# A change to a kernel

A Trainium2 kernel in raw Bass. Each change is traced through the code before it is run; then its result is given, and at the end why.

## The inputs

The reference program's inputs, by name, type and shape:

~~~text
x: float32 [625, 768]
src: int32 [10000]
dst: int32 [10000]
edge_type_34: int32 [10000]
edge_type_8: int32 [10000]
L0_gnn_W1: float32 [8, 768, 768]
L0_gnn_root1: float32 [768, 768]
L0_gnn_b1: float32 [768]
L0_gnn_W2: float32 [8, 768, 768]
L0_gnn_root2: float32 [768, 768]
L0_gnn_b2: float32 [768]
L1_gnn_W_rel: float32 [34, 768, 768]
L1_gnn_W_root: float32 [768, 768]
L1_gnn_b_rgcn: float32 [768]
L1_gnn_W_gcn: float32 [768, 768]
L1_gnn_b_gcn: float32 [768]
L2_gnn_W1: float32 [768, 768]
L2_gnn_a_src1: float32 [8, 96]
L2_gnn_a_dst1: float32 [8, 96]
L2_gnn_b1: float32 [768]
L2_gnn_W2: float32 [768, 768]
L2_gnn_a_src2: float32 [1, 768]
L2_gnn_a_dst2: float32 [1, 768]
L2_gnn_b2: float32 [768]
L3_gnn_W: float32 [64, 64]
L3_gnn_attn_l: float32 [1, 12, 64]
L3_gnn_attn_r: float32 [1, 12, 64]
L3_gnn_W_res: float32 [64, 64]
~~~

## The kernel

This version passes the check below. Parts that the changes do not touch are left out, as marked.

~~~python
from contextlib import ExitStack
import concourse.bass as bass
from concourse import mybir
ALU = mybir.AluOpType
ACT = mybir.ActivationFunctionType
AX = mybir.AxisListType
F32 = mybir.dt.float32
F32R = mybir.dt.float32r
F16 = mybir.dt.float16
I32 = mybir.dt.int32
P = 128
N, D, E = 625, 768, 10000
NG = -(-N // P)
NP = NG * P
LAST = N - (NG - 1) * P
KT = D // P
HALF = D // 2
EP, EC = 125, 80
# ... lines 19 to 21 left out
H3, C3 = 12, 64
# ... lines 23 to 30 left out
CW = NP // 2
EPS = 1e-5
ds = bass.ds
def gnn_kernel(nc, a, out):
    ctx = ExitStack()
    with ctx:
        def sb(name, shape, dt=F32):
            return ctx.enter_context(nc.sbuf_tensor(name, shape, dt))
        def sem(name):
            return ctx.enter_context(nc.semaphore(name))
        x = sb("x", [P, NG, D])
        h = sb("h", [P, NG, D])
        hT_hi = sb("hT_hi", [P, KT, NP], F32R)
        hT_lo = sb("hT_lo", [P, KT, NP], F32R)
# ... lines 45 to 63 stand in the diff
        rad = counts[:].rearrange("p a g n -> p (a g n)").bitcast(F16)
        RC = 10
        oh_lo = rad[:, 0:2 * RC * P].rearrange("p (b c n) -> p b c n", b=2, c=RC)
# ... lines 67 to 74 left out
        has, rank, key, urow = (ctw[:, NP * i:NP * (i + 1)] for i in range(4))
        ov_f = ctw[0:1, NP * 4:NP * 4 + 4 * TO * R1].rearrange("p (a b) -> p a b", a=4)
# ... lines 77 to 103 left out
        rs = edge([EP, NG])
# ... lines 105 to 140 left out
        ident = sb("ident", [P, P])
        iota = sb("iota", [P, P + 2])
        iota16 = sb("iota16", [P, NP + 1], F16)
        z16 = sb("z16", [P, 512], F16)
        bst = sb("bst", [P, NG, 2, 6])
        mv = sb("mv", [P, NG, 2])
        var = sb("var", [P, NG])
        std = sb("std", [P, NG])
# ... lines 149 to 158 stand in the diff
        bd_lo = sb("bd_lo", [P, 2, P], F32R)
        w64 = arena[0:64, 9088:9344].rearrange("p (k n) -> p k n", k=2)
        ps = ctx.enter_context(nc.psum_tensor("ps", [P, 8, 512], F32))
        psf = ps[:].rearrange("p b n -> p (b n)")
        U = nc.dram_tensor("U", [R1 * NP, D], F32, kind="Internal").ap()
        UMAIN = R1 * TO * P
# ... lines 165 to 179 stand in the diff
        u_st = [sem(f"u_st{g}") for g in range(NG)]
        hc_in = [sem("hc_in0"), sem("hc_in1")]
        vw_in = [sem("vw_in0"), sem("vw_in1")]
# ... lines 183 to 192 stand in the diff
        Q_G1, Q_G2 = Q_GCN + 2, Q_GCN + 4
        Q_END = Q_G2 + 2
        Q_REL = Q_L1 + 2
        S_REL = NG * Q_REL
# ... lines 197 to 202 stand in the diff
            return list(range(stride * i // n, stride * (i + 1) // n))
        def lists_at(k, j=None, i=None):
            if i is None:
# ... lines 206 to 209 left out
        assert ZN * ZR >= UMAIN - R0 * NP
# ... lines 211 to 216 left out
        def sums(c0, g=None):
            if g is None:
                return ps[:, 0:NG, :] if c0 == 0 else psf[:, 512 * NG:512 * NG + 256 * NG].rearrange("p (g n) -> p g n", g=NG)
            return psf[:, ds(512 * g, 512)] if c0 == 0 else psf[:, ds(512 * NG + 256 * g, 256)]
        @block.sync
        def _(sp):
# ... lines 223 to 230 left out
            def load(it, o, src):
                sp.wait_ge(S["w_lo"], o + 2 * it + 1)
# ... lines 233 to 237 left out
            def store(it, o, r, hf):
                for g in range(NG):
                    sp.wait_ge(S["evac"], 5 * (o + 2 * it) + g + 3)
                    sp.dma_start(U[ds(r * NP + g * P, P), hf * HALF:(hf + 1) * HALF], ust[:, g, :]).then_inc(u_st[g], 16)
            def phase(Wr, root, o, nr, after):
                def pair(it):
                    for j in range(2):
                        load(it, o + 2 + j, rel(Wr, it + 1, j))
                        store(it, o + j, it, j)
                        f = 2 * it + j + (0 if o == Q_C1 else ZN // 2)
                        sp.dma_start(U[ds(f * ZR + R0 * NP, ZR), :].rearrange("r (c n) -> (r c) n", n=256).rearrange("(t p) n -> p t n", p=96),
                                     z16[0:96].bitcast(F32).unsqueeze(1).to_broadcast([96, ZR * D // 256 // 96, 256])
                                     ).then_inc(S["u_zero"], 16)
# ... lines 251 to 257 left out
                if o == Q_C2:
# ... lines 259 to 261 left out
                    sp.dma_start(urow_d.rearrange("(r n) o -> r (n o)", n=NP), urow).then_inc(S["urow_st"], 16)
# ... lines 263 to 303 left out
            sp.wait_ge(S["w_lo"], Q_REL + 2 * R1 + 2)
            sp.wait_ge(S["ov_ok"], 1)
            n_ov = sp.value_load(ov[0:1, 0, NV:NV + 1], min_val=0, max_val=NV)
            def further_w(c):
                r = sp.value_load(ov[0:1, 0, ds(c, 1)], min_val=0, max_val=R1 - 1)
# ... lines 309 to 317 left out
                load(0, Q_G1 + k, halves(a["L2_gnn_W1"], k))
            def spread(row, j, buf, done):
                sp.dma_start(buf[:, j, :], row.rearrange("o n -> (o n)").partition_broadcast(P)).then_inc(done, 16)
# ... lines 321 to 351 stand in the diff
            for k, past in enumerate(("elu_m", "elu_e")):
                sp.wait_ge(S[past], 1)
                load(0, Q_G2 + k, halves(a["L2_gnn_W2"], k))
# ... lines 355 to 360 left out
            sp.wait_ge(S["x_ok"], 1)
# ... lines 362 to 365 left out
        def _(pool):
            pool.memset(x[:, NG - 1, :], 0.0).then_inc(S["consts"], 1)
            pool.memset(ident[:], 0.0).then_inc(S["consts"], 1)
# ... lines 369 to 383 left out
            pool.iota(iota16[:], [[1, NP + 1]], base=0, channel_multiplier=0, allow_small_or_imprecise_dtypes=True).then_inc(S["consts"], 1)
            pool.iota(iota128[:], [[P, EC]], base=0, channel_multiplier=0, allow_small_or_imprecise_dtypes=True).then_inc(S["consts"], 1)
            def indices(table, it, j, k):
                pool.tensor_copy(ixb[:, j:j + GB], ix[:, table, ds(GU * it + j, GB)]).then_inc(S["pool_idx"], 1)
                pool.wait_ge(S["pool_idx"], NT // GB * k + 2 * it + j // GB + 1)
                pool.sem_inc(S["pool_nop"], 1)
# ... lines 390 to 409 left out
            def urow_out(it, j):
                pool.wait_ge(k_in[j], 16 * GB * it + 16 * GB * (NT // GU + 1))
                pool.tensor_copy(ix[:, 3, ds(GU * it + GB * j, GB)], urow_g[:, GB * j:GB * (j + 1)]).then_inc(S["urow_ok"], 1)
            def lookup(it, first):
                for j in range(2):
                    indices(1, it, GB * j, 1)
                    if not (first and j == 0):
                        pool.wait_ge(S["urow_ok"], 2 * it + j - 1 + 1)
                        pool.sem_inc(S["pool_nop"], 1)
# ... lines 419 to 425 left out
            pool.sem_inc(S["urow_ok"], 1)
# ... lines 427 to 438 left out
            with pool.Fori(0, R1 // 2) as it:
                for j in range(2):
                    pool.wait_ge(S["hc_tp"], 6 * it + 3 * j + 3)
                    pool.tensor_copy(lixb[:, j, :], lidx[:, ds(2 * TC * it + TC * j, TC)]).then_inc(S["lix_ok"], 1)
                    pool.wait_ge(S["lix_ok"], 2 * it + j + 1)
                    pool.sem_inc(S["pool_nop"], 1)
# ... lines 445 to 462 left out
        def _(act):
            cp, rl = ACT.Copy, ACT.Relu
            def split(it, o):
                act.wait_ge(w_in[o % 2], 16 * (it + o // 2 + 1))
                act.wait_ge(S["steps"], 5 * (o + 2 * it) + 5)
                act.activation(w_hi[:, o % 2], raw[:, o % 2], cp).then_inc(S["w_hi"], 1)
# ... lines 469 to 478 left out
            def transpose(k, fn):
                for kt in range(KT):
                    act.wait_ge(S["hT_tp"], KT * k + kt + 1)
                    b = 2 * (kt % 2)
                    act.activation(hT_hi[:, kt, :], psf[:, 512 * b:512 * b + NP], fn).then_inc(S["hT_hi"], 1)
            def phase(o, nr, st):
                def pair(it, first=False):
                    for j in range(2):
                        split(it, o + j + 1)
                        for g in range(NG):
                            evac(it, o + j, g, ust[:, g, :], None if first and j == 0 else 16 * (st + 2 * it + j))
# ... lines 490 to 499 left out
            def hc_part(it, j, i):
                act.wait_ge(S["hc_tp"], 6 * it + 3 * j + i + 7)
                act.activation(hc[j][0][:, 2 * i:2 * i + 2, :], ps[:, 7, :].rearrange("p (k n) -> p k n", k=2), rl).then_inc(S["hc_hi"], 1)
            def relations(o, st):
# ... lines 504 to 509 left out
                def pair(it, last):
                    for rr in range(2):
                        for j in range(2):
                            end = last and rr == 1
                            if not (end and j == 1):
                                act.wait_ge(w_in[1 - j], 16 * (2 * it + rr + j + Q_REL // 2 + 1))
                                act.wait_ge(S["steps"], S_REL + 4 * TC * it + TC * (2 * rr + j) + 10)
                                act.activation(w_hi[:, 1 - j], raw[:, 1 - j], cp).then_inc(S["w_hi"], 1)
                            for g in range(TC):
                                k = TC * (2 * rr + j) + g
                                act.wait_ge(S["steps"], S_REL + 4 * TC * it + k + 11)
                                act.wait_ge(u_st[TC * j + g], 16 * (2 * it + rr + st))
                                act.activation(ust[:, TC * j + g, :], ps[:, g, 0:HALF], cp).then_inc(S["evac"], 1)
                                if TC * j + g < 3 and not end:
                                    hc_part(it + rr, 1 - rr, TC * j + g)
# ... lines 525 to 532 left out
                act.sem_inc(S["evac"], S_SKIP)
            def further():
# ... lines 535 to 538 left out
                def tile(c):
                    for j in range(2):
                        act.wait_ge(vw_in[j], 16 * c + 16)
                        act.activation(w_hi[:, j], raw[:, j], cp).then_inc(S["v_hi"], 1)
                        if j == 0:
                            for i in range(2):
                                act.wait_ge(S["hc_tp"], 3 * R1 + 6 + 2 * c + i + 1)
                                act.activation(hv_hi[:, 3 * i:3 * i + 3, :], ps[:, 2 + i, 0:HALF].rearrange("p (k n) -> p k n", n=P),
                                               rl).then_inc(S["hc_hi"], 1)
                    r = act.value_load(ov[0:1, 0, ds(c, 1)], min_val=0, max_val=R1 - 1)
                    k = act.value_load(ov[0:1, 1, ds(c, 1)], min_val=0, max_val=TO - 1)
                    for j in range(2):
                        act.wait_ge(S["v_mm"], 2 * c + j + 1)
                        act.wait_ge(v_st[j], 16 * c + 16)
                        act.activation(ust[:, j, :], ps[:, j, 0:HALF], cp).then_inc(S["v_ev"], 1)
                    for j in range(2):
                        act.wait_ge(S["v_ev"], 2 * c + j + 1)
                        act.dma_start(U[ds(r * (TO * P) + k * P, P), j * HALF:(j + 1) * HALF], ust[:, j, :]).then_inc(v_st[j], 16)
# ... lines 557 to 559 left out
            act.sem_inc(S["evac"], 2)
            for j in range(2):
                act.sem_inc(v_st[j], 16)
# ... lines 563 to 572 left out
            for s in range(NG):
                act.wait_ge(S["ct_tp"], s + 1)
                b = 4 + 2 * (s % 2)
                act.activation(CT[:, s, :], psf[:, 512 * b:512 * b + NP], cp).then_inc(S["ct_cp"], 1)
            act.wait_ge(S["deg_ok"], 1)
            act.activation(std[:], deg[:], ACT.Sqrt).then_inc(S["deg_sq"], 1)
            transpose(3, cp)
            def dense(q, dst):
                for k in range(2):
                    if q + k + 1 < Q_SPLIT[q]:
                        split(0, q + k + 1)
                    for g in range(NG):
                        evac(0, q + k, g, dst(g, k), None)
            dense(Q_GCN, lambda g, k: R[:, g, k * HALF:(k + 1) * HALF])
            ln(2)
            transpose(4, rl)
# ... lines 589 to 626 stand in the diff
                if H == 1:
                    heads(0, NG, True)
                else:
# ... lines 630 to 635 stand in the diff
            tiles_(0, lambda b, t: pt[:, b, :])
            for k in range(2):
                act.wait_ge(S["elu_m"], k + 1)
                c = slice(k * HALF, (k + 1) * HALF)
                act.activation(R[:, :, c], R[:, :, c], ACT.Exp).then_inc(S["elu_e"], 1)
# ... lines 641 to 646 stand in the diff
            ln(3)
            transpose(6, rl)
            for i in range(2 * NG):
                g = i % NG
                act.wait_ge(S["ft_mm"], i + 1)
                src = psf[:, FT_BANK[i % 3] * 512:FT_BANK[i % 3] * 512 + D]
                if i < NG:
                    act.activation(R[:, g, :].rearrange("p (h c) -> p h c", c=C3 + 1)[:, :, 0:C3],
                                   src.rearrange("p (h c) -> p h c", c=C3), cp).then_inc(S["ft_ev"], 1)
                else:
                    act.activation(h[:, g, :], src, cp).then_inc(S["ft_ev"], 1)
# ... lines 658 to 663 left out
        def _(dve):
            n_chain = [0]
            def link(ins):
                n_chain[0] += 1
                ins.then_inc(S["chain"], 1)
                dve.wait_ge(S["chain"], n_chain[0])
# ... lines 670 to 673 left out
            def ln(i, groups=range(NG)):
# ... lines 675 to 683 left out
                for g in range(NG):
                    dve.tensor_scalar(h[:, g, :], x[:, g, :], mv[:, g, 0:1], rstd[:, g:g + 1],
                                      ALU.subtract, ALU.mult).then_inc(S["ln_h"], 1)
            def transpose(k, relu):
                for kt in range(KT):
                    dve.wait_ge(S["hT_hi"], KT * k + kt + 1)
                    b = 2 * (kt % 2)
                    src, hi = psf[:, 512 * b:512 * b + NP], hT_hi[:, kt, :].bitcast(F32)
                    if relu:
                        dve.scalar_tensor_tensor(hT_lo[:, kt, :], src, 0.0, hi, ALU.max, ALU.subtract).then_inc(S["hT_lo"], 1)
                    else:
                        dve.tensor_tensor(hT_lo[:, kt, :], src, hi, ALU.subtract).then_inc(S["hT_lo"], 1)
            def split(it, o):
                dve.wait_ge(S["w_hi"], o + 2 * it + 1)
                dve.tensor_tensor(w_lo[:, o % 2], raw[:, o % 2], w_hi[:, o % 2].bitcast(F32), ALU.subtract).then_inc(S["w_lo"], 1)
            def sort(between):
# ... lines 700 to 708 left out
                dve.tensor_copy(rs[:], pre[:, :, EC - 1]).then_inc(S["srt_rs"], 1)
# ... lines 710 to 732 left out
                for s in range(EC // RC):
# ... lines 734 to 744 left out
                    dve.tensor_tensor(val_hi[0:EP, b], oh_hi[0:EP].unsqueeze(2).to_broadcast([EP, RC, 4, NT]),
                                      vals[:, c0:c0 + RC, :].unsqueeze(3).to_broadcast([EP, RC, 4, NT]), ALU.mult).then_inc(S["srt_rhs"], 1)
# ... lines 747 to 839 left out
            def bias(o, v, j):
# ... lines 841 to 845 left out
            def relations(o, v, stride, side):
# ... lines 847 to 855 left out
                def pair(it, sides, last=False):
                    for rr in range(2):
                        for j in range(2):
                            end = last and rr == 1
                            if not (end and j == 1):
                                dve.wait_ge(S["w_hi"], Q_REL + 4 * it + 2 * rr + j + 2)
                                dve.tensor_tensor(w_lo[:, 1 - j], raw[:, 1 - j], w_hi[:, 1 - j].bitcast(F32), ALU.subtract).then_inc(S["w_lo"], 1)
                            for g in range(TC):
                                if TC * j + g < 3 and not end:
                                    hc_part(it + rr, 1 - rr, TC * j + g)
                                if sides:
                                    for t in sides_at(stride, TC * (2 * rr + j) + g, 4 * TC):
                                        if not (isinstance(it, int) and stride * it + t + LEAD >= NT):
                                            side(it, stride, t + LEAD)
# ... lines 870 to 897 left out
            def phase(o, nr, v, stride=0, side=None):
# ... lines 899 to 901 left out
                def pair(it, sides):
                    for j in range(2):
                        split(it, o + j + 1)
                        if sides:
                            for i in range(5 * j, 5 * j + 5):
                                for t in sides_at(stride, i):
                                    ahead(it, t)
# ... lines 909 to 955 left out
                bias(o + 2 * nr, v, 1).then_inc(S["vec_ok"], 1)
                dve.wait_ge(S["vec_ok"], v + 1)
            def counts_out(part):
                dve.wait_ge(S["c_pe"], NT * (part + 1) + 2)
# ... lines 960 to 969 left out
            dve.sem_inc(S["w_lo"], 2)
            dve.sem_inc(S["w_done"], 2)
            dve.sem_inc(S["hc_lo"], 1)
            dve.sem_inc(S["v_lo"], 2)
# ... lines 974 to 986 left out
            dve.sem_inc(S["bd_ok"], 1)
# ... lines 988 to 1004 left out
            dve.sem_inc(S["deg_ok"], 1)
            dve.wait_ge(S["ct_tp"], NG)
            dve.tensor_scalar(C, C, 0.0, NEG, ALU.is_equal, ALU.mult)
            dve.wait_ge(S["deg_sq"], 1)
# ... lines 1009 to 1014 left out
            dve.tensor_tensor(x[:], x[:], vec[:, 1, :].unsqueeze(1).to_broadcast([P, NG, D]), ALU.add).then_inc(S["vec_ok"], 1)
            dve.wait_ge(S["vec_ok"], 4)
            dve.wait_ge(S["evac"], 5 * (Q_GCN + 2) + 2)
            for g in range(NG):
                dve.tensor_scalar(R[:, g, 0:D], R[:, g, 0:D], dinv[:, g:g + 1], None, ALU.mult).then_inc(S["gcn_y"], 1)
            for i in range(2 * NG):
                j, cols = i // 2, slice((i % 2) * HALF, (i % 2 + 1) * HALF)
                if j and i % 2 == 0:
                    dve.wait_ge(S["gcn_ev"], i)
                    stats(j - 1)
                dve.wait_ge(S["gcn_mm"], i + 1)
                ins = dve.scalar_tensor_tensor(x[:, j, cols], ps[:, 2 + i % 2, 0:HALF], dinv[:, j:j + 1], x[:, j, cols], ALU.mult, ALU.add)
                ins.then_inc(S["gcn_ev"], 1)
            dve.wait_ge(S["gcn_ev"], 2 * NG)
# ... lines 1029 to 1031 left out
            link(dve.tensor_scalar(h[:, :, 0:NP], CT, 0.0, NEG, ALU.is_equal, ALU.mult))
            dve.tensor_scalar(CT, CT, 1.0, None, ALU.max).then_inc(S["ln_c"], 1)
            split(0, Q_G1 + 1)
            dve.wait_ge(S["ln_cc"], 1)
            dve.tensor_tensor(CT, CT, h[:, :, 0:NP], ALU.add).then_inc(S["ct_ln"], 1)
            def heads_of(n, g):
                H, c = HEADS[n]
                return R[:, g, 0:H * (c + 1)].rearrange("p (h c) -> p h c", c=c + 1) if H > 1 else R[:, g, 0:c].unsqueeze(1)
            def scores(n, v, parts):
                H, c = HEADS[n]
                for k in range(2):
                    dve.wait_ge(v_in[(v + k) % 2], 16 * ((v + k) // 2 + 1))
                for g, h0, h1, done, value in parts:
                    dve.wait_ge(done, value)
                    t = [arena[:, 2560 + 1280 * k:2560 + 1280 * k + (h1 - h0) * c].rearrange("p (h c) -> p h c", c=c) for k in range(2)]
                    for k in range(2):
                        ins = dve.tensor_tensor(t[k], heads_of(n, g)[:, h0:h1, 0:c],
# ... lines 1049 to 1101 stand in the diff
                hd = 2 * it + j
                base = steps * hd
                o = ps[:, 6 + j, 0:NG * (c + 1)].rearrange("p (g c) -> p g c", c=c + 1)
                dve.wait_ge(s["o_mm"], 5 * hd + 7)
                dve.tensor_scalar(rz[:, j, :].unsqueeze(2), o[:, :, c:c + 1], 1e-16, None, ALU.add if n == 0 else ALU.max).then_inc(s["o_r"], 1)
                dve.wait_ge(s["o_r"], base + 1)
                dve.reciprocal(rz[:, j, :], rz[:, j, :]).then_inc(s["o_r"], 1)
                dve.wait_ge(s["o_r"], base + 2)
                put(hd, o[:, :, 0:c], rz[:, j, :].unsqueeze(2).to_broadcast([P, NG, c]), s, base)
            def all_heads(n, put, steps, beside=None):
# ... lines 1112 to 1127 stand in the diff
                with dve.Fori(1, H // 2 - 1) as it:
                    pair(it, False, False)
                pair(H // 2 - 1, False, True)
# ... lines 1131 to 1138 stand in the diff
            def elu_parts(k):
                c = slice(k * HALF, (k + 1) * HALF)
                if k == 0:
                    dve.wait_ge(v_in[0], 64)
                dve.wait_ge(A[0]["o_ev"], H2 // 2 * (k + 1) + 2)
                dve.sem_inc(S["dve_nop"], 1)
                link(dve.tensor_tensor(h[:, :, c], h[:, :, c], vec[:, 0, c].unsqueeze(1).to_broadcast([P, NG, HALF]), ALU.add))
                dve.tensor_scalar(R[:, :, c], h[:, :, c], 0.0, None, ALU.min).then_inc(S["elu_m"], 1)
                dve.wait_ge(S["elu_m"], k + 1)
                link(dve.tensor_scalar(h[:, :, c], h[:, :, c], 0.0, None, ALU.max))
            def elu(k):
# ... lines 1150 to 1155 stand in the diff
            dve.sem_inc(S["vec_ok"], 1)
            for k in range(2):
                elu(k)
            dve.wait_ge(S["elu_v"], 2)
            dve.memset(R[:, :, D:D + 1], 1.0).then_inc(S["bd_ok"], 1)
            transpose(5, False)
            split(0, Q_G2)
# ... lines 1163 to 1174 stand in the diff
            for g in range(NG):
                b = 4 + 2 * (g % 2)
                if g:
                    dve.wait_ge(A[1]["o_ev"], g)
                    stats(g - 1)
                dve.wait_ge(A[1]["o_mm"], g + 1)
                link(dve.tensor_scalar(rz[:, 0, g:g + 1], ps[:, b + 1, HALF:HALF + 1], 1e-16, None, ALU.add))
                link(dve.reciprocal(rz[:, 0, g:g + 1], rz[:, 0, g:g + 1]))
                for k in range(2):
                    cols = slice(k * HALF, (k + 1) * HALF)
                    ins = dve.scalar_tensor_tensor(x[:, g, cols], ps[:, b + k, 0:HALF], rz[:, 0, g:g + 1], x[:, g, cols], ALU.mult, ALU.add)
                ins.then_inc(A[1]["o_ev"], 1)
            dve.wait_ge(A[1]["o_ev"], NG)
# ... lines 1188 to 1191 left out
            def residual(hd, o, r, s, base):
                t = kinv[:]
                cols = ds(hd * C3, C3)
                dve.tensor_tensor(t, o, r, ALU.mult).then_inc(s["o_r"], 1)
                dve.wait_ge(s["o_r"], base + 3)
                dve.tensor_tensor(t, t, h[:, :, cols], ALU.add).then_inc(s["o_r"], 1)
                dve.wait_ge(s["o_r"], base + 4)
                dve.scalar_tensor_tensor(x[:, :, cols], t, 0.0, x[:, :, cols], ALU.max, ALU.add).then_inc(s["o_ev"], 1)
                dve.wait_ge(s["o_ev"], hd + 3)
            all_heads(2, residual, 4)
            dve.sem_inc(S["x_ok"], 1)
        @block.tensor
        def _(pe):
            def transpose(k, half_done=None):
                for kt in range(KT):
                    b = 2 * (kt % 2)
                    if half_done is not None and kt % (KT // 2) == 0:
                        pe.wait_ge(half_done, kt // (KT // 2) + 1)
                    if kt >= 2:
                        pe.wait_ge(S["hT_lo"], KT * k + kt - 1)
                    for g in range(NG):
                        ins = pe.transpose(psf[:, 512 * b + P * g:512 * b + P * (g + 1)], h[:, g, P * kt:P * (kt + 1)], ident[:])
                    ins.then_inc(S["hT_tp"], 1)
            def step(it, o, g):
                s = 5 * (o + 2 * it) + g
                if g == 0:
                    pe.wait_ge(S["w_lo"], o + 2 * it + 3)
                pe.wait_ge(S["evac"], s + 1)
                acc = ps[:, (o + g) % 2, 0:HALF]
                product(acc, (hT_hi, hT_lo), o % 2, slice(P * g, P * (g + 1))).then_inc(S["steps"], 1)
# ... lines 1222 to 1235 left out
            def c_side(part):
                def side(it, stride, o):
                    t = o + stride * it
                    g = group(it, stride, o)
                    pe.wait_ge(S["c_oh"], NT * part + t + 1)
# ... lines 1241 to 1244 left out
                    pe.matmul(bank(g, CW), oh_d[:, b, :], oh_s[:, b, 0:CW], start=False, stop=True, skip_group_check=True).then_inc(S["c_pe"], 1)
# ... lines 1246 to 1272 left out
            def phase(o, nr, stride=0, side=None):
                def pair(it, sides):
                    for j in range(2):
                        for g in range(NG):
                            step(it, o + j, g)
                            if sides:
                                for t in sides_at(stride, 5 * j + g):
                                    if not (isinstance(it, int) and stride * it + t >= NT):
                                        side(it, stride, t)
# ... lines 1282 to 1342 left out
            def relations(stride, side):
# ... lines 1344 to 1359 left out
                def pair(it, sides, last=False):
                    for rr in range(2):
                        for j in range(2):
                            for g in range(TC):
                                k = TC * (2 * rr + j) + g
                                if g == 0:
                                    pe.wait_ge(S["w_lo"], Q_REL + 4 * it + 2 * rr + j + 3)
                                if j + g == 0:
                                    pe.wait_ge(S["hc_lo"], 6 * it + 3 * rr + 4)
                                pe.wait_ge(S["evac"], S_REL + 4 * TC * it + k + 1)
                                product(ps[:, g, 0:HALF], hc[rr], j, slice(P * g, P * (g + 1))).then_inc(S["steps"], 1)
                                if TC * j + g < 3 and not (last and rr == 1):
                                    hc_part(it + rr, 1 - rr, TC * j + g)
                                if sides:
                                    for t in sides_at(stride, k, 4 * TC):
                                        side(it, stride, t)
# ... lines 1376 to 1382 left out
                pe.sem_inc(S["steps"], S_SKIP)
            def further():
                pe.wait_ge(S["evac"], 5 * Q_GCN + 2)
                n_ov = pe.value_load(ov[0:1, 0, NV:NV + 1], min_val=0, max_val=NV)
                def tile(c):
# ... lines 1388 to 1398 left out
                    for j in range(2):
                        pe.wait_ge(S["v_lo"], 2 * c + j + 3)
                        product(ps[:, j, 0:HALF], (hv_hi, hv_lo), j, slice(0, P)).then_inc(S["v_mm"], 1)
                each_further(pe, n_ov, tile)
                pe.wait_ge(S["v_ev"], n_ov * 2)
            pe.sem_inc(S["l_pe"], 2)
            pe.sem_inc(S["hc_tp"], 6)
            pe.sem_inc(S["steps"], 10)
            pe.sem_inc(S["c_pe"], 2)
            pe.sem_inc(S["agg_pe"], GB)
# ... lines 1409 to 1417 left out
            pe.matmul(ps[:, 6, 0:NG], ones[0:EP, :], rs[:], start=True, stop=True).then_inc(S["srt_ps"], 1)
# ... lines 1419 to 1436 left out
            for s in range(NG):
                if s >= 2:
                    pe.wait_ge(S["ct_cp"], s - 1)
# ... lines 1440 to 1442 left out
                ins.then_inc(S["ct_tp"], 1)
# ... lines 1444 to 1448 left out
            pe.wait_ge(S["gcn_y"], NG)
            pe.wait_ge(S["ct_cp"], NG)
            for i in range(2 * NG):
                j, cols = i // 2, slice((i % 2) * HALF, (i % 2 + 1) * HALF)
                if i >= 2:
                    pe.wait_ge(S["gcn_ev"], i - 1)
                acc = ps[:, 2 + i % 2, 0:HALF]
                for s in range(NG):
                    pe.matmul(acc, CT[:, s, P * j:P * (j + 1)], R[:, s, cols], start=(s == 0), stop=False)
                pe.matmul(acc, ident[:], R[:, j, cols], start=False, stop=True).then_inc(S["gcn_mm"], 1)
# ... lines 1459 to 1462 left out
                for g in range(NG):
                    step(0, Q_G1 + k, g)
            def rows(n):
# ... lines 1466 to 1488 stand in the diff
                    pe.wait_ge(s["p_ok"], k + 11)
                    for g in range(NG):
                        ins = pe.matmul(ps[:, 6 + j, (c + 1) * g:(c + 1) * (g + 1)], pt[:, b, P * g:P * (g + 1)],
                                        R[:, t, ds((2 * it + j) * (c + 1), c + 1)], start=False, stop=True, skip_group_check=True)
                    ins.then_inc(s["o_mm"], 1)
# ... lines 1494 to 1505 stand in the diff
            for j in range(2):
                head_rows(0, 0, j)
            tiles_(0)
            transpose(5, S["elu_v"])
            pe.wait_ge(S["hT_lo"], 6 * KT)
            for k in range(2):
                for g in range(NG):
# ... lines 1513 to 1518 stand in the diff
                if g >= 2:
                    pe.wait_ge(A[1]["o_ev"], g - 1)
                for k, (c0, c1) in enumerate(((0, HALF), (HALF, D + 1))):
# ... lines 1522 to 1524 left out
                ins.then_inc(A[1]["o_mm"], 1)
# ... lines 1526 to 1560 left out
~~~

## The check

Each version is built for the chip and then run in the instruction-level simulator with its race detector on. The run must end, and the outputs must be finite and agree with the reference within bounds. A version can fail by a data race, a semaphore race, a deadlock, NaN or inf, wrong values, a read of memory that it has not written, or a refusal by the build. The simulator fills memory that was never written with NaN and refuses most reads of bytes that still belong to an earlier tile.

## Change 1, to the kernel above

~~~diff
--- before.py
+++ after.py
@@ -45,19 +45,24 @@
         w_hi = sb("w_hi", [P, 2, KT, HALF], F32R)
         w_lo = sb("w_lo", [P, 2, KT, HALF], F32R)
         R = sb("R", [P, NG, 780])
+        with nc.sbuf_tensor("arena_head", [P, 1280], F32):
+            with nc.sbuf_tensor("mrow", [P, 2, NP], F32R) as mrow:
+                pass
         arena = sb("arena", [P, 6528 + GB * D])
         raw = arena[:, 0:4608].rearrange("p (b k n) -> p b k n", b=2, k=KT)
         ust = arena[:, 4608:6528].rearrange("p (g n) -> p g n", g=NG)
         gat = arena[:, 6528:6528 + GB * D].rearrange("p (b n) -> p b n", b=GB)
         rowS = arena[:, 0:1280].rearrange("p (b n) -> p b n", b=2)
-        rowM = arena[:, 1280:2560].rearrange("p (b n) -> p b n", b=2)
         zt = arena[:, 2560:5760].rearrange("p (b n) -> p b n", b=NG)
         pt = arena[:, 5760:7040].rearrange("p (b n) -> p b n", b=2)
-        alT = arena[0:H3, 7680:8320]
-        rowZ = arena[:, 8320:9600].rearrange("p (b n) -> p b n", b=2)
+        alT = arena[0:2 * H3, 7680:8320]
+        rowD = arena[:, 8320:9600].rearrange("p (b n) -> p b n", b=2)
         mx_scr = [arena[:, o:o + NP] for o in (7040, 9600, 10240)]
-        hrow = arena[0:2 * NG, 10880:10880 + 2 * P].rearrange("p (b n) -> p b n", b=2)
+        with nc.sbuf_tensor("ident_r", [P, P], F32R) as ident_r:
+            with nc.sbuf_tensor("ones_r", [P, P], F32R) as ones_r:
+                pass
         onehot = sb("onehot", [P, MB, P])
+        cl_hi, cl_lo = (t[:].rearrange("p j k n -> p (j k n)")[:, 0:NG * NP].rearrange("p (g n) -> p g n", g=NG) for t in (w_hi, w_lo))
         counts = sb("counts", [P, 2, NG, NP])
         C = counts[:, 0]
         CT = counts[:, 1]
@@ -149,10 +154,11 @@
         rstd = sb("rstd", [P, NG])
         deg = sb("deg", [P, NG])
         dinv = sb("dinv", [P, NG])
-        al = sb("al", [P, 3, NG, H3])
+        al_all = sb("al", [P, NG * 4 * H3])
         mxt = sb("mxt", [P, 2, NG])
         mz = sb("mz", [P, 2, NG])
-        mcol = sb("mcol", [P, 2, 2, NG])
+        mcol = sb("mcol", [P, 2, NG])
+        mpart = sb("mpart", [P, 2, NG, 2], F32R)
         rz = sb("rz", [P, 2, NG])
         bd = arena[:, 8832:9088].rearrange("p (k n) -> p k n", k=2)
         bd_hi = sb("bd_hi", [P, 2, P], F32R)
@@ -165,15 +171,14 @@
         urow_d = nc.dram_tensor("urow_d", [R1 * NP, 1], F32, kind="Internal").ap()
         h_d = nc.dram_tensor("h_d", [NP, D], F32, kind="Internal").ap()
         kinv_d = nc.dram_tensor("kinv_d", [NP, R0 + R1], F32, kind="Internal").ap()
-        rows_d = nc.dram_tensor("rows_d", [3, H3, NP], F32, kind="Internal").ap()
-        terms_d = nc.dram_tensor("terms_d", [3, H3, 2, NP], F32, kind="Internal").ap()
+        rows_d = nc.dram_tensor("rows_d", [3, 2 * H3, NP], F32, kind="Internal").ap()
         S = {n: sem(n) for n in (
             "x_in edges_in dve_nop w64_in consts vec_ok ln_var ln_std ln_h hT_tp hT_hi hT_lo "
             "w_hi w_lo steps evac pool_idx pool_nop msg_oh agg_pe acc_out "
             "srt_rs srt_ps srt_rhs srt_mm srt_tab cnt_oh cnt_pe k_inv kinv_st w_pr w_done "
             "key_ok key_tp ov_ok urow_st urow_ok u_zero l_oh l_pe l_ix h_st lix_ok hc_tp hc_hi hc_lo "
             "v_in v_hi v_lo v_mm v_ev "
-            "c_oh c_pe ct_tp ct_cp deg_ok deg_sq gcn_y gcn_mm gcn_ev x_ok ln_c ln_cc ct_ln "
+            "c_oh c_pe ct_tp ct_cp deg_ok deg_sq gcn_y gcn_mm gcn_ev x_ok ln_c ln_cc ct_ln cl_hi "
             "elu_v elu_m elu_e bd_z bd_tp bd_ok ft_mm ft_ev chain out_st").split()}
         w_in = [sem("w_in0"), sem("w_in1")]
         v_in = [sem("v_in0"), sem("v_in1")]
@@ -183,10 +188,11 @@
         v_st = [sem(f"v_st{j}") for j in range(2)]
         k_in = [sem("k_in0"), sem("k_in1")]
         g_in = [sem(f"g_in{b}") for b in range(GB)]
-        A = [{m: sem(f"{m}_{n}") for m in ("al_ok row_tp row_cp row_st rs0 rd0 rm0 mx mx_ok z_ok l_ok d_ok p_ok o_mm o_ev"
-                                           + (" rs1 rd1 rm1 o_r" if n != 1 else "")).split()} for n in range(3)]
+        A = [{m: sem(f"{m}_{n}") for m in ("al_ok row_tp row_cp row_st rs0 rd0 mx mx_ok cl_ok c_ok z_ok l_ok p_ok o_mm o_ev"
+                                           + (" rs1 rd1 o_r" if n != 1 else "")).split()} for n in range(3)]
         FT_BANK = (0, 4, 6)
         HEADS = ((H2, C2), (1, D), (H3, C3))
+        AL = [al_all[:, 0:NG * 4 * H].rearrange("p (g k h) -> p g k h", g=NG, k=4) for H, _ in HEADS]
         Q_C1, Q_C2 = 0, 2 * (R0 + 1)
         Q_L1 = 2 * Q_C2
         Q_GCN = Q_L1 + 2 * (R1 + 1)
@@ -197,6 +203,8 @@
         S_SKIP = 2 * R1 * (NG - TC)
         Q_SPLIT = {Q_GCN: Q_G1 + 1, Q_G1: Q_G2, Q_G2: Q_END}
         ST_C1, ST_C2, ST_L1 = 0, 2 * R0, 4 * R0
+        def terms(b):
+            return ps[:, 4 * b:4 * b + 2, 0:NP // 2]
         block = ctx.enter_context(nc.Block())
         LEAD = 2
         def sides_at(stride, i, n=10):
@@ -321,31 +329,24 @@
             def attention(n, v, bias):
                 H, s = HEADS[n][0], A[n]
                 sp.wait_ge(s["row_cp"], 1)
-                sp.dma_start(rows_d[n, 0:H, :], alT[0:H, :]).then_inc(s["row_st"], 16)
+                sp.dma_start(rows_d[n, 0:2 * H, :], alT[0:2 * H, :]).then_inc(s["row_st"], 16)
                 sp.wait_ge(s["row_st"], 16)
                 for j in range(min(H, 2)):
                     spread(rows_d[n, j:j + 1, :], j, rowS, s[f"rs{j}"])
+                for j in range(min(H, 2)):
+                    spread(rows_d[n, H + j:H + j + 1, :], j, rowD, s[f"rd{j}"])
                 if bias is not None:
                     vector(bias, v)
-                def head(it, j, more):
-                    hd = 2 * it + j
-                    sp.wait_ge(s["row_cp"], hd + 2)
-                    sp.dma_start(terms_d[n, ds(hd, 1)].rearrange("o k (g p) -> (o k g) p", p=P), hrow[:, j, :]).then_inc(s["row_st"], 16)
-                    if more:
-                        spread(rows_d[n, ds(hd + 2, 1), :], j, rowS, s[f"rs{j}"])
-                    sp.wait_ge(s["row_st"], 16 * hd + 32)
-                    sp.wait_ge(s["z_ok"], 5 * hd + 5)
-                    spread(terms_d[n, ds(hd, 1), 0, :], j, rowZ, s[f"rd{j}"])
-                    sp.wait_ge(s["l_ok"], 5 * hd + 5)
-                    spread(terms_d[n, ds(hd, 1), 1, :], j, rowM, s[f"rm{j}"])
-                if H == 1:
-                    head(0, 0, False)
-                else:
+                def pair(it):
+                    for j in range(2):
+                        sp.wait_ge(s["row_cp"], 2 * it + j + 2)
+                        spread(rows_d[n, ds(2 * it + j + 2, 1), :], j, rowS, s[f"rs{j}"])
+                    for j in range(2):
+                        sp.wait_ge(s["z_ok"], 5 * (2 * it + j) + 5)
+                        spread(rows_d[n, ds(2 * it + j + 2 + H, 1), :], j, rowD, s[f"rd{j}"])
+                if H > 1:
                     with sp.Fori(0, H // 2 - 1) as it:
-                        for j in range(2):
-                            head(it, j, True)
-                    for j in range(2):
-                        head(H // 2 - 1, j, False)
+                        pair(it)
             vector("L2_gnn_a_src1", 4)
             vector("L2_gnn_a_dst1", 5)
             attention(0, 6, "L2_gnn_b1")
@@ -589,38 +590,41 @@
             act.wait_ge(S["ln_c"], 1)
             act.activation(CT, CT, ACT.Ln).then_inc(S["ln_cc"], 1)
             dense(Q_G1, lambda g, k: R[:, g, 0:H2 * (C2 + 1)].rearrange("p (h c) -> p h c", c=C2 + 1)[:, 4 * k:4 * k + 4, 0:C2])
+            def logs(n):
+                if n == 0:
+                    act.wait_ge(S["ct_ln"], 1)
+                for t in range(NG):
+                    act.activation(cl_hi[:, t, :], CT[:, t, :], cp).then_inc(S["cl_hi"], 1)
             def rows(n):
                 H, s = HEADS[n][0], A[n]
                 act.wait_ge(s["row_tp"], 1)
-                act.activation(alT[0:H, :], psf[0:H, 1024:1024 + NP], cp).then_inc(s["row_cp"], 1)
+                act.activation(alT[0:2 * H, :], psf[0:2 * H, 1024:1024 + NP], cp).then_inc(s["row_cp"], 1)
             def head_rows(n, it, j):
                 s = A[n]
                 hd = 2 * it + j
-                if not (isinstance(it, int) and it == 0):
-                    act.wait_ge(s["row_st"], 16 * hd)
                 act.wait_ge(s["row_tp"], hd + 2)
-                act.activation(hrow[:, j, :], ps[0:2 * NG, 2 + j, 0:P], cp).then_inc(s["row_cp"], 1)
+                act.activation(mrow[0:2, j, :], psf[0:2, 1024:1024 + NP], cp).then_inc(s["row_cp"], 1)
             def tiles_(n, out_tile):
                 H, s = HEADS[n][0], A[n]
-                act.sem_inc(s["z_ok"], 10)
                 def z(it, i):
                     j, t = i // NG, i % NG
                     if t == 0:
                         act.wait_ge(s[f"rd{j % 2}"], 16 * (it + j // 2) + 16)
                     act.wait_ge(s["p_ok"], 10 * it + i + 6)
-                    act.activation(zt[:, t, :], rowZ[:, j % 2, :], ACT.Identity,
-                                   bias=al[:, 0, t, ds(2 * it + j, 1)]).then_inc(s["z_ok"], 1)
+                    act.activation(zt[:, t, :], rowD[:, j % 2, :], rl,
+                                   bias=AL[n][:, t, 3, ds(2 * it + j, 1)], scale=0.8).then_inc(s["z_ok"], 1)
                 def e(it, i):
-                    act.wait_ge(s["d_ok"], 10 * it + i + 1)
+                    act.wait_ge(s["l_ok"], 10 * it + i + 1)
                     if H > 1:
                         act.wait_ge(s["o_mm"], 10 * it + i + 1)
-                    act.activation(out_tile(i % 2, i % NG), zt[:, i % NG, :], ACT.Exp).then_inc(s["p_ok"], 1)
+                    act.activation(out_tile(i % 2, i % NG), zt[:, i % NG, :], ACT.Exp,
+                                   bias=AL[n][:, i % NG, 2, ds(2 * it + i // NG, 1)]).then_inc(s["p_ok"], 1)
                 def heads(it, m, last):
                     for i in range(m):
                         if not (last and i + 3 >= m):
                             z(it, i + 3)
                         e(it, i)
-                        if i % NG == 3 and not last:
+                        if i % NG == 4 and not last:
                             head_rows(n, it + 1, i // NG)
                 for i in range(3):
                     z(0, i)
@@ -630,6 +634,7 @@
                     with act.Fori(0, H // 2 - 1) as it:
                         heads(it, 2 * NG, False)
                     heads(H // 2 - 1, 2 * NG, True)
+            logs(0)
             rows(0)
             for j in range(2):
                 head_rows(0, 0, j)
@@ -641,6 +646,7 @@
             split(0, Q_G2)
             transpose(5, cp)
             dense(Q_G2, lambda g, k: R[:, g, k * HALF:(k + 1) * HALF])
+            logs(1)
             rows(1)
             head_rows(1, 0, 0)
             tiles_(1, lambda b, t: h[:, t, 0:NP])
@@ -1049,53 +1055,56 @@
                                                 vec[:, (v + k) % 2, h0 * c:h1 * c].rearrange("p (h c) -> p h c", c=c), ALU.mult)
                     link(ins)
                     for k in range(2):
-                        ins = dve.tensor_reduce(al[:, k, g, h0:h1], t[k], AX.X, ALU.add)
+                        ins = dve.tensor_reduce(AL[n][:, g, k, h0:h1], t[k], AX.X, ALU.add)
                     link(ins)
                 dve.sem_inc(A[n]["al_ok"], 1)
                 dve.sem_inc(S["vec_ok"], 2)
-                link(dve.tensor_scalar(al[:, 2, :, 0:H], al[:, 0, :, 0:H], 0.2, None, ALU.mult))
+                for k, slope in ((2, 0.2), (3, 0.8)):
+                    ins = dve.tensor_scalar(AL[n][:, :, k, :], AL[n][:, :, 0, :], slope, None, ALU.mult)
+                link(ins)
+            def logs(n):
+                for t in range(NG):
+                    dve.wait_ge(S["cl_hi"], NG * n + t + 1)
+                    ins = dve.tensor_tensor(cl_lo[:, t, :], CT[:, t, :], cl_hi[:, t, :].bitcast(F32), ALU.subtract)
+                ins.then_inc(A[n]["cl_ok"], 1)
             def maximum(n, it, j, groups):
                 s = A[n]
                 hd = 2 * it + j
                 first = isinstance(it, int) and it == 0
                 m = mz[:, j, :].unsqueeze(2)
-                d = al[:, 1, :, ds(hd, 1)]
+                d = AL[n][:, :, 1, ds(hd, 1)]
                 for g in groups:
                     if g == 0:
                         dve.wait_ge(s[f"rs{j}"], 16 * it + 16)
                         if not first or j:
-                            dve.wait_ge(s["mx"], 7 * hd)
+                            dve.wait_ge(s["mx"], 8 * hd)
                     if g >= 3:
-                        dve.wait_ge(s["mx"], 7 * hd + g - 2)
+                        dve.wait_ge(s["mx"], 8 * hd + g - 2)
                     dve.sem_inc(S["dve_nop"], 1)
                     dve.tensor_tensor_reduce(mx_scr[g % 3], rowS[:, j, :], C[:, g, :], 1.0, -3.0e38, ALU.add, ALU.max,
                                              mxt[:, j, g:g + 1]).then_inc(s["mx"], 1)
                 if NG - 1 in groups:
-                    dve.wait_ge(s["mx"], 7 * hd + 5)
+                    dve.wait_ge(s["mx"], 8 * hd + 5)
                     dve.tensor_tensor(m, mxt[:, j, :].unsqueeze(2), d, ALU.add).then_inc(s["mx"], 1)
-                    dve.wait_ge(s["mx"], 7 * hd + 6)
+                    dve.wait_ge(s["mx"], 8 * hd + 6)
                     dve.scalar_tensor_tensor(m, m, 0.2, m, ALU.mult, ALU.max).then_inc(s["mx"], 1)
                     if not first:
                         dve.wait_ge(s["row_tp"], hd)
-                    dve.wait_ge(s["mx"], 7 * hd + 7)
+                    dve.wait_ge(s["mx"], 8 * hd + 7)
                     dve.sem_inc(S["dve_nop"], 1)
-                    dve.scalar_tensor_tensor(mcol[:, j, 1, :].unsqueeze(2), d, 0.2, m, ALU.mult, ALU.subtract)
-                    dve.tensor_tensor(mcol[:, j, 0, :].unsqueeze(2), d, m, ALU.subtract).then_inc(s["mx_ok"], 1)
-            def leaky(n, it, i):
+                    dve.scalar_tensor_tensor(mpart[:, j, :, 0:1], d, 0.2, m, ALU.mult, ALU.subtract)
+                    dve.scalar_tensor_tensor(mcol[:, j, :].unsqueeze(2), d, 0.2, m, ALU.mult, ALU.subtract).then_inc(s["mx"], 1)
+                    dve.wait_ge(s["mx"], 8 * hd + 8)
+                    dve.tensor_tensor(mpart[:, j, :, 1:2], mcol[:, j, :].unsqueeze(2), mpart[:, j, :, 0:1].bitcast(F32),
+                                      ALU.subtract).then_inc(s["mx_ok"], 1)
+            def logits(n, it, i):
                 s = A[n]
                 k = 10 * it + i
-                j, t = i // NG, i % NG
-                if t == 0:
-                    dve.wait_ge(s[f"rm{j}"], 16 * it + 16)
-                dve.wait_ge(s["z_ok"], k + 11)
-                dve.sem_inc(S["dve_nop"], 1)
-                dve.scalar_tensor_tensor(zt[:, t, :], rowM[:, j, :], al[:, 2, t, ds(2 * it + j, 1)], zt[:, t, :],
-                                         ALU.add, ALU.max).then_inc(s["l_ok"], 1)
-            def masked(n, it, i):
-                s = A[n]
                 t = i % NG
-                dve.wait_ge(s["l_ok"], 10 * it + i + 11)
-                dve.tensor_tensor(zt[:, t, :], zt[:, t, :], CT[:, t, :], ALU.add).then_inc(s["d_ok"], 1)
+                dve.wait_ge(s["z_ok"], k + 1)
+                dve.wait_ge(s["c_ok"], k + 1)
+                z = zt[:, t, :].rearrange("p (b n) -> p b n", b=2)
+                dve.tensor_tensor(z, z, terms(i % 2), ALU.add).then_inc(s["l_ok"], 1)
             def head_out(n, it, j, put, steps):
                 H, c = HEADS[n]
                 s = A[n]
@@ -1112,16 +1121,13 @@
                 H = HEADS[n][0]
                 def pair(it, first, last):
                     for i in range(2 * NG):
-                        leaky(n, it, i)
-                        if i:
-                            masked(n, it, i - 1)
+                        logits(n, it, i)
                         if i % NG < 3 and not last:
                             maximum(n, it + 1, i // NG, ((0, 1), (2, 3), (4,))[i % NG])
                         if i == 3 and not first:
                             head_out(n, it - 1, 1, put, steps)
                         if i == NG + 3:
                             head_out(n, it, 0, put, steps)
-                    masked(n, it, 2 * NG - 1)
                 for j in range(2):
                     maximum(n, 0, j, range(NG))
                 pair(0, True, False)
@@ -1131,8 +1137,8 @@
                 if beside:
                     beside()
                 head_out(n, H // 2 - 1, 1, put, steps)
-            for n in range(3):
-                dve.sem_inc(A[n]["l_ok"], 10)
+            dve.tensor_copy(ident_r[:], ident[:])
+            dve.tensor_scalar(ones_r[:], ident[:], 0.0, 1.0, ALU.mult, ALU.add)
             dve.memset(R[:, :, 0:H2 * (C2 + 1)].rearrange("p g (h c) -> p g h c", c=C2 + 1)[:, :, :, C2:C2 + 1], 1.0).then_inc(S["bd_ok"], 1)
             dve.wait_ge(S["w_lo"], Q_G1 + 4)
             scores(0, 4, [(g, H2 // 2 * k, H2 // 2 * (k + 1), S["evac"], 5 * (Q_G1 + k) + g + 3) for k in range(2) for g in range(NG)])
@@ -1150,6 +1156,7 @@
                 c = slice(k * HALF, (k + 1) * HALF)
                 dve.wait_ge(S["elu_e"], k + 1)
                 dve.scalar_tensor_tensor(h[:, :, c], R[:, :, c], -1.0, h[:, :, c], ALU.add, ALU.add).then_inc(S["elu_v"], 1)
+            logs(0)
             all_heads(0, lambda hd, o, r, s, base: dve.tensor_tensor(h[:, :, ds(hd * C2, C2)], o, r, ALU.mult).then_inc(s["o_ev"], 1), 2,
                       lambda: elu_parts(0))
             elu_parts(1)
@@ -1163,12 +1170,10 @@
             split(0, Q_G2 + 1)
             dve.wait_ge(S["w_lo"], Q_G2 + 4)
             scores(1, 7, [(g, 0, 1, S["evac"], 5 * (Q_G2 + 1) + g + 3) for g in range(NG)])
+            logs(1)
             maximum(1, 0, 0, range(NG))
             for t in range(NG):
-                leaky(1, 0, t)
-                if t:
-                    masked(1, 0, t - 1)
-            masked(1, 0, NG - 1)
+                logits(1, 0, t)
             dve.wait_ge(v_in[1], 80)
             link(dve.tensor_tensor(x[:], x[:], vec[:, 1, :].unsqueeze(1).to_broadcast([P, NG, D]), ALU.add))
             dve.sem_inc(S["vec_ok"], 1)
@@ -1466,23 +1471,48 @@
                 H, s = HEADS[n][0], A[n]
                 pe.wait_ge(s["al_ok"], 1)
                 for g in range(NG):
-                    ins = pe.transpose(psf[0:H, 1024 + P * g:1024 + P * (g + 1)], al[:, 0, g, 0:H], ident[:])
+                    ins = pe.transpose(psf[0:2 * H, 1024 + P * g:1024 + P * (g + 1)],
+                                       AL[n][:, g, 0:2, :].rearrange("p k h -> p (k h)"), ident[:])
                 ins.then_inc(s["row_tp"], 1)
             def head_rows(n, it, j):
                 s = A[n]
                 hd = 2 * it + j
-                if not (isinstance(it, int) and it == 0):
-                    pe.wait_ge(s["row_cp"], hd)
+                pe.wait_ge(s["row_cp"], hd + 1)
                 pe.wait_ge(s["mx_ok"], hd + 1)
-                pe.transpose(ps[0:2 * NG, 2 + j, 0:P], mcol[:, j].rearrange("p k g -> p (k g)"), ident[:]).then_inc(s["row_tp"], 1)
+                for g in range(NG):
+                    ins = pe.transpose(psf[0:2, 1024 + P * g:1024 + P * (g + 1)], mpart[:, j, g, :].bitcast(F32), ident[:])
+                ins.then_inc(s["row_tp"], 1)
+            def log_terms(n, it, i):
+                s = A[n]
+                j, t = i // NG, i % NG
+                if t == 0:
+                    pe.wait_ge(s["row_cp"], 2 * it + j + 2)
+                if not (isinstance(it, int) and it == 0 and i < 2):
+                    pe.wait_ge(s["l_ok"], 10 * it + i - 1)
+                for b in range(2):
+                    c = slice(NP // 2 * b, NP // 2 * (b + 1))
+                    acc = terms(i % 2)[:, b, :]
+                    pe.matmul(acc, ident_r[:], cl_hi[:, t, c], start=True, stop=False)
+                    pe.matmul(acc, ident_r[:], cl_lo[:, t, c], start=False, stop=False)
+                    ins = pe.matmul(acc, ones_r[0:2, :], mrow[0:2, j, c], start=False, stop=True)
+                ins.then_inc(s["c_ok"], 1)
+            def first_terms(n):
+                if n < 2:
+                    pe.wait_ge(A[n]["cl_ok"], 1)
+                for i in range(2):
+                    log_terms(n, 0, i)
             def tiles_(n):
                 H, c = HEADS[n]
                 s = A[n]
                 for m, v in (("o_mm", 2), ("o_ev", 2)):
                     pe.sem_inc(s[m], v)
-                def one(it, j, t):
-                    k = 5 * (2 * it + j) + t
-                    b = (5 * j + t) % 2
+                first_terms(n)
+                def one(it, j, t, last):
+                    i = 5 * j + t
+                    k = 10 * it + i
+                    b = i % 2
+                    if not (last and i >= 2 * NG - 2):
+                        log_terms(n, it + (i + 2) // (2 * NG), (i + 2) % (2 * NG))
                     if t == 0:
                         pe.wait_ge(s["o_ev"], 2 * it + j + 1)
                         pe.matmul(ps[:, 6 + j, :], z16[:, 0:P], z16[:], start=True, stop=True)
@@ -1494,12 +1524,12 @@
                 with pe.Fori(0, H // 2 - 1) as it:
                     for j in range(2):
                         for t in range(NG):
-                            one(it, j, t)
+                            one(it, j, t, False)
                             if t == 2:
                                 head_rows(n, it + 1, j)
                 for j in range(2):
                     for t in range(NG):
-                        one(H // 2 - 1, j, t)
+                        one(H // 2 - 1, j, t, True)
             for n in range(3):
                 pe.sem_inc(A[n]["p_ok"], 10)
             rows(0)
@@ -1513,6 +1543,9 @@
                     step(0, Q_G2 + k, g)
             rows(1)
             head_rows(1, 0, 0)
+            first_terms(1)
+            for i in range(2, NG):
+                log_terms(1, 0, i)
             pe.wait_ge(A[1]["p_ok"], NG + 10)
             for g in range(NG):
                 b = 4 + 2 * (g % 2)
~~~

### Trace

1. Hunks in order.
 - Allocations: `mrow` sits at arena columns 1280:2560 (after a 1280-column head). `rowM`, `rowZ` and `hrow` go. `alT` has 2*H3 = 24 partitions. `rowD` is 8320:9600. `ident_r` and `ones_r` share onehot's first bytes. `cl_hi`/`cl_lo` are the first 3200 columns of `w_hi`/`w_lo`.
 - Small tiles: `al_all` with views `AL`, `mcol`, new `mpart`. DRAM: `rows_d` has 2*H3 rows.
 - Semaphores: `cl_hi`, `cl_ok`, `c_ok` in; `rm*`, `d_ok` out. `terms(b)` is banks 4b and 4b+1.
 - SP: `attention` spreads rowS and rowD only.
 - ACT: `logs`, `rows`, `head_rows`, `z`, `e`; initial z_ok 10 gone.
 - DVE: slopes, `logs`, `maximum` with 8 counts, `logits`; initial l_ok 10 gone.
 - PE: `rows`, `head_rows`, `log_terms`, `first_terms`.

2. Algebra. Leaky(s+d) = 0.2(s+d) + relu(0.8(s+d)). `z` gives relu(0.8*rowD + AL[3]) with AL[3] = 0.8s. PSUM holds CT + (0.2d - m). `e` adds AL[2] = 0.2s as bias. The sum equals the old logit. The transpose of `AL[n][:, g, 0:2, :]` puts s in rows 0..H-1 and d in H..2H-1. The spreads read rows `j` and `H + j`, later `2it+j+2` and that plus H, so the last for H=12 is row 23. The layout agrees.

3. Masked columns. For a column with no edge, m is about 0.2*NEG after the leaky step, so the logit is about 0.8*NEG and exp gives 0. The `1e-16` terms keep the reciprocal finite. Hi and lo parts of both terms are kept, so reduced F32R precision is compensated.

4. Who writes AL[2] and AL[3] before ACT reads them? `al_ok` fires before the slopes, so the `rows` path alone does not cover it. ACT reaches `z(0,0)` only after `head_rows(0,0,j)`, whose row_tp follows `pe.wait_ge(s["mx_ok"], hd + 1)`, and DVE raises mx_ok after `link(ins)` of the slopes. Ordered. AL[1] overwrites AL[0]'s bytes: scores(1) waits for Q_G2 evacuations, which ACT issues after its last layer 0 exp.

5. w_hi reuse. ACT `logs(0)` follows `dense(Q_G1)`, whose evacuations wait for every product, so PE has finished with both slots, and those products needed DVE's w_lo. DVE overwrites w_lo only after `wait_ge(S["cl_hi"], ...)`. Afterwards `split(0, Q_G2)` overwrites w_hi slot 0: ACT's last exp waited l_ok 10it+10, hence `c_ok`, hence the last PE read. `logs(1)` rebuilds both after the G2 products; counts run 6..10, matching `NG * n + t + 1`. Layer 2 reuses them; `Q_END = Q_G2 + 2`, so no printed split comes later. Lines 1526 to 1560 and 658 to 663 are left out.

6. ident_r and ones_r. DVE writes both before `scores(0)`; PE reads after `cl_ok`, raised by a much later DVE instruction behind linked waits. `ident*0 + 1` is 1. `MB` is not printed; the old onehot users in the aggregation precede this point through the `w_hi` wait of `split(0, Q_G1 + 1)`. Their lines are left out, so nothing more can be claimed.

7. mrow overlaps raw. At layer 0 ACT writes it after mx_ok, and raw's last DVE reads precede that. The next load to columns 0:2304 waits `elu_m` 1, which DVE raises in `beside` after the last logits, so after the last PE read of mrow. Load 1 (2304:4608) waits elu_e, after ACT's exps, which covers zt.

8. maximum: 5 reductions, add, leaky, mcol = 8; waits 8hd+5..8 agree. mpart hi carries no increment of its own, but mcol's follows it on DVE, a strict FIFO engine where by the Trainium skill's VectorE page the next op starts after the pipe drains; the wait on mx 8hd+8 then covers both. mpart reuse needs transpose hd-2: row_tp ≥ hd, with one count from `rows`, is exact.

9. PE first trip, it=0. first_terms gives c_ok 2. `one(0,0,0)` issues terms 2 after l_ok 1, which logits(0) supplies from z_ok 1 and c_ok 1. It then waits p_ok 11: exp(0) needs l_ok 1. At i=3, terms 5 need row_cp 3, present from both initial head rows, and l_ok 4; logits(3) has c_ok 4 from i=1.
 DVE maximum(1,0) waits rs0 32; SP sends it after row_cp 2. PE head_rows(1,0) waits row_cp 3 and mx_ok 3, after DVE i=2. ACT copies at i=4, row_tp 4. Does that overwrite mrow[0] too soon? e(4) waited l_ok 5, so c_ok 5: all five slot 0 reads are over.

10. Middle and end. At i=8, terms for (it+1, 0) wait row_cp 2it+4, supplied after e(4), and l_ok 10it+9, from logits(8). DVE at i=8 waits o_mm 10it+7, from PE i=4. head_rows(it+1,1) waits row_cp 2it+4, also present. Last pair: `last and i >= 2 * NG - 2` stops terms 10 and 11. c_ok ends at 5H, as logits expects. Could PE and ACT block each other? ACT at i=9 waits for PE head_rows issued at i=7, which needs earlier exps, `row_cp` 2it+4 from ACT's copy after e(4) and `mx_ok` 2it+4 from DVE's i=7, none of which needs ACT's i=9. No cycle.

11. SP. rowD for hd+2 waits `z_ok` 5hd+5 without an offset: exactly five reads of hd. With the initial 10 gone this is right. For it=1, row_cp 5 comes after e(9) of pair 0; rd for head 4 is needed at z(1,10), later. One DMA per rs/rd semaphore is in flight. Layer 1 uses only rs0 and rd0, which exist.

12. PSUM. Terms use banks 0,1,4,5, rows 2,3, outputs 6,7. DVE reads at most one PSUM tensor in `logits`. Reuse waits l_ok 10it+i-1, exactly logits(i-2). Layer 1's outputs in banks 4,5 start after p_ok 15, after all logits. Layer 2 terms wait row_cp 2. transpose(5) waits elu_v. Each bank has its own start flag on its first matmul, as the zero-region rule in the Trainium skill's PSUM page needs.

13. Operands. All three term matmuls have F32R on both sides, 320 columns in one bank; transposes are F32 through bitcast, F32 out. K=2 from partition 0 is legal. The small tiles grow by about 280 bytes.

14. Weighing. No fault follows from the printed lines. The riskiest access is ACT's rewrite of `mrow[0:2, j, :]` while PE may still read it, closed by e's `act.wait_ge(s["l_ok"], 10 * it + i + 1)` before head_rows at `i % NG == 4`. Residual risk: the released-tensor aliases and MB. Forecast: it passes.

Verdict before the run: it passes the check (chance of passing: 80 in 100).

### Result

The version passed the check. It also gave the right result on a Trainium2 chip.

## Why change 1 passed

A near version deadlocked:

~~~text
DeadlockException: Deadlock detected!
simulate(): machine quiescent with 6 timeline(s) still parked — deadlock:
  The program has branches, so an instruction said to be still to come may never run.
  Core 0: PE is stuck at I-20650 (EventSemaphore, just before kernel.py:1495): cl_ok_2 (Sem239) is 0 and must be >= 1. Nothing found on this core adds to it.
  Core 0: DVE is stuck at I-6804 (TensorTensor, kernel.py:1107): c_ok_2 (Sem240) is 0 and must be >= 1. PE I-20656 (Matmult, kernel.py:1497) would add 1, but comes 6 instructions after I-20650, where PE is stuck; 19 more instructions would add to it.
[cut]
~~~

From that version to this one:

~~~diff
--- before.py
+++ after.py
@@ -1498,5 +1498,6 @@
                 ins.then_inc(s["c_ok"], 1)
             def first_terms(n):
-                pe.wait_ge(A[n]["cl_ok"], 1)
+                if n < 2:
+                    pe.wait_ge(A[n]["cl_ok"], 1)
                 for i in range(2):
                     log_terms(n, 0, i)
~~~

The easiest place to break is the start of layer 2. `first_terms(n)` waits on `A[n]["cl_ok"]`, and each `n` has its own semaphore. Only DVE's `logs(n)` raises it, and the printed code calls only `logs(0)` and `logs(1)`. Layer 2 builds no new log parts and reads those of layer 1 again. The line `if n < 2:` keeps PE from waiting for an increment that no instruction makes.

The near version lacks that line. Its message shows PE parked on `cl_ok_2`, which is 0 and must be at least 1, with "Nothing found on this core adds to it". DVE's TensorTensor then waits for `c_ok_2`, which PE's Matmult I-20656 would raise six instructions after the stuck wait. The rule comes from the code and the message: a wait needs an increment on that very semaphore.

Skipping the wait leaves no gap in the data order. PE has already passed `A[1]["cl_ok"]`, raised after layer 1's `cl_hi` and `cl_lo` were complete. The last printed weight split, `split(0, Q_G2 + 1)`, precedes `logs(1)`, so no printed line rewrites those bytes. Layer 2's other input, `mrow`, is covered by `row_cp`.

The trace in hindsight. The forecast was right. Step 5 came nearest the deciding place: it saw that `logs(1)` rebuilds the parts and "Layer 2 reuses them". It never asked which increment a layer 2 wait on `cl_ok` would meet, and no step quotes `if n < 2:`. The riskiest access was put at `mrow` instead.

Step 8 is false in "the next op starts after the pipe drains". The VectorE page says an op that is not held starts earlier, and that the drain is no data-visibility fence. The recounted semaphore values of steps 8 to 11 hold.

Steps 5 and 6 rested partly on left-out lines, step 6 also on the unprinted `MB`. The order of ACT's ft reads before layer 2's terms also needs left-out lines. The simulator and chip passes show no failure from them in those runs.

To carry over. When a semaphore is made per layer and one layer reuses data prepared by an earlier one, check for each layer index that some instruction increments the semaphore its wait names, or that the wait is skipped and an earlier wait on the same engine covers the data.
